# A change to a kernel

A Trainium2 kernel in raw Bass. Each change is traced through the code before it is run; then its result is given, and at the end why.

## The inputs

From the reference program:

~~~python
kernel_name = 'mk_adaln_ffn_d1_seqx_r4_26e5df'
_drawn_inputs = setup_inputs
def setup_inputs(seed: int=0):
    np.random.seed(seed)
    _w = jnp.asarray
    def _rec_inputs():
        import jax
        import jax.numpy as jnp
        _rk = jax.random.key(seed)
        x = -7.109e-05 + 0.9999 * jax.random.normal(jax.random.fold_in(_rk, 1), (128, 64, 1024), jnp.float32)
        _lenS = 64 - jax.random.randint(jax.random.fold_in(_rk, 7), (128,), 0, max(1, 64 // 4) + 1, jnp.int32)
        _lenS2 = 64 - jax.random.randint(jax.random.fold_in(_rk, 8), (128,), 0, max(1, 64 // 4) + 1, jnp.int32)
        itok_B_0_15 = jax.random.randint(jax.random.fold_in(_rk, 11), (128,), 0, 16, jnp.int32)
        return (x, itok_B_0_15)
    x, itok_B_0_15 = _rec_inputs()
    def _L0_cond_setup():
        import jax, jax.numpy as jnp
        import numpy as np
        B, C, T = (64, 64, 1024)
        S, D = (16, 64)
        key = jax.random.key(seed)
        k1, k2, k3 = jax.random.split(key, 3)
        x = jax.random.normal(k1, (B, C, T), dtype=jnp.float32)
        condition = jax.random.randint(k2, (B,), 0, S, dtype=jnp.int64)
        bound = float(np.sqrt(6.0 / C))
        weights = jax.random.uniform(k3, (S, C, D), dtype=jnp.float32, minval=-bound, maxval=bound)
        return {'x': x, 'condition': condition, 'weights': weights}
    _L0_cond_all = _L0_cond_setup()
    _L0_cond_in = {k: v for k, v in _L0_cond_all.items() if k in ('weights',)}
    del _L0_cond_all
    def _L0_ffn_setup():
        import jax, jax.numpy as jnp
        import numpy as np
        BATCH, TOK, DIM, OUT = (4, 512, 1024, 1024)
        E, R, TOP_K = (8, 16, 2)
        SCALING = 16.0 / R
        key = jax.random.key(seed)
        ks = jax.random.split(key, 6)
        return {'x': jax.random.normal(ks[0], (BATCH, TOK, DIM), dtype=jnp.float32), 'W_base': jax.random.normal(ks[1], (OUT, DIM), dtype=jnp.float32) / np.sqrt(DIM), 'b_base': jax.random.normal(ks[2], (OUT,), dtype=jnp.float32) * 0.01, 'W_gate': jax.random.normal(ks[3], (E, DIM), dtype=jnp.float32) * 0.01, 'A': jax.random.normal(ks[4], (E, R, DIM), dtype=jnp.float32) / np.sqrt(DIM), 'B': jax.random.normal(ks[5], (OUT, OUT // OUT * R * 0 + R), dtype=jnp.float32)[None].repeat(E, 0) * 0.0 + jax.random.normal(ks[5], (E, OUT, R), dtype=jnp.float32) * 0.02}
    _L0_ffn_all = _L0_ffn_setup()
    _L0_ffn_in = {k: v for k, v in _L0_ffn_all.items() if k in ('W_base', 'b_base', 'W_gate', 'A', 'B')}
    del _L0_ffn_all
    return {'x': x, 'itok_B_0_15': itok_B_0_15, 'L0_cond_weights': _L0_cond_in['weights'], 'L0_ffn_W_base': _L0_ffn_in['W_base'], 'L0_ffn_b_base': _L0_ffn_in['b_base'], 'L0_ffn_W_gate': _L0_ffn_in['W_gate'], 'L0_ffn_A': _L0_ffn_in['A'], 'L0_ffn_B': _L0_ffn_in['B']}
def setup_inputs(seed=0):
    import zlib
    import numpy as np
    out = dict(_drawn_inputs(seed))
    spreads = {}
    factors = {'L0_ffn_b_base': 8.0}
    for name, (base, spread) in spreads.items():
        noise = np.random.default_rng([zlib.crc32(name.encode()), seed]).standard_normal(out[name].shape)
        drawn = base * np.exp(spread * noise) if base else spread * noise
        out[name] = jnp.asarray(drawn.astype(out[name].dtype))
    for name, factor in factors.items():
        out[name] = (out[name] * factor).astype(out[name].dtype)
    return out
~~~

## The kernel

This version passes the check below. Parts that the changes do not touch are left out, as marked.

~~~python
from contextlib import ExitStack
import concourse.bass as bass
from concourse import mybir
F32 = mybir.dt.float32
F32R = mybir.dt.float32r
I32 = mybir.dt.int32
U32 = mybir.dt.uint32
BF16 = mybir.dt.bfloat16
ALU = mybir.AluOpType
ACT = mybir.ActivationFunctionType
P = 128
BANK = 512
BASE_COLS = [312, 448, 264]
L, Q, R = 0, 1, 2
B11, B21, B22, NT4, T1, T2, T3 = range(7)
A11, A12, A21, A22 = range(4)
WARM_UP = 10
def adaln_ffn(nc, x, x_t, cond, cond_w, w_t, b_t, b_base, out):
    ROWS, T = x.shape
    C, S, D = cond_w.shape
    ER, O = b_t.shape
    COLS = w_t.shape[1]
    HG = COLS - O
    E = HG - ER
    RANK = ER // E
    TILES = ROWS // P
    KT = T // P
    KH = KT // 2
    PAIRS = TILES // 2
    width = [n + HG * (c == L) for c, n in enumerate(BASE_COLS)]
    at = [sum(width[:c]) for c in range(3)]
    base_at = [sum(BASE_COLS[:c]) for c in range(3)]
    H_AT = BASE_COLS[L]
    L_AT = H_AT + ER
    NS = width[Q]
    assert C == D == P // 2 and ER == P and E == 8 and sum(BASE_COLS) == O and width[L] == NS <= BANK
    with ExitStack() as ctx:
        def sb(name, shape, dt=F32):
            return ctx.enter_context(nc.sbuf_tensor(name, shape, dt))
        def shared(name, other, shape):
            with nc.sbuf_tensor(name, shape, F32) as whole:
                pass
            return whole, sb(other, shape, F32R)
        def psum(name):
            return ctx.enter_context(nc.psum_tensor(name, [P, BANK], F32))
        def sem(name):
            return ctx.enter_context(nc.semaphore(name))
# ... lines 48 to 56 left out
        bias = sb("bias", [P, COLS])
        ident = sb("ident", [P, P])
        expert = sb("expert", [P, E])
        raw = [sb(f"raw{j}", [P, KH, P]) for j in range(4)]
# ... lines 61 to 64 left out
        mix = [sb(f"mix{t}", [P, 2, P], F32R) for t in range(2)]
        o_sb = [sb(f"o_sb{t}", [P, O]) for t in range(2)]
# ... lines 67 to 73 left out
        e = sb("e", [P, 1])
        den = sb("den", [P, 1])
        e_inv = sb("e_inv", [P, 1])
        eq0 = sb("eq0", [P, E])
        hw = sb("hw", [P, ER])
        hwt_hi = sb("hwt_hi", [P, P], F32R)
        hwt_lo = sb("hwt_lo", [P, P], F32R)
        ps_1 = psum("ps_1")
        ps_6 = psum("ps_6")
        ps_5 = psum("ps_5")
        ps_r = psum("ps_r")
        ps_out = [psum(f"ps_out{c}") for c in range(3)]
        ps_hwt = psum("ps_hwt")
        ps_expert, ps_eq1, ps_route = (ps_hwt[:, P + j * E:P + (j + 1) * E] for j in range(3))
        S2_AT, S3_AT, S1_AT = 0, 1, 2
        s2_hi, s2_lo, s2 = s_hi[S2_AT], s_lo[S2_AT], s_sum[S2_AT]
        s3_hi, s3_lo, s3 = s_hi[S3_AT], s_lo[S3_AT], s_sum[S3_AT]
        s1_hi, s1_lo, s1 = s_hi[S1_AT], s_lo[S1_AT], s_sum[S1_AT]
# ... lines 92 to 119 left out
        s_s_lo = {j: sem(f"S{j}_lo_ready") for j in (1, 2, 3, 4)}
        s_p = {j: sem(f"P{j}_summed") for j in (1, 2, 3, 4, 5, 6, 7)}
        s_r_sum = [sem(f"zR{t}_summed") for t in range(2)]
# ... lines 123 to 128 left out
        s_z_lo = [[sem(f"z{t}{c}_lo_ready") for c in range(3)] for t in range(2)]
        s_x_in = [sem(f"x_in{t}") for t in range(2)]
        s_seed = [sem(f"out{c}_seeded") for c in range(3)]
# ... lines 132 to 135 left out
        s_mixed = [[sem(f"mixed{t}{c}") for c in range(3)] for t in range(2)]
# ... lines 137 to 140 left out
        s_eq = sem("eq_ready")
        s_e = sem("exp_ready")
        s_den = sem("den_ready")
        s_e_inv = sem("e_inv_ready")
        s_route = sem("route_ready")
        s_hw = sem("hw_ready")
        s_hwt = sem("hwt_ready")
        s_hwt_hi = sem("hwt_hi_ready")
        s_hwt_lo = sem("hwt_lo_ready")
        s_out_mm = [[sem(f"out{t}{c}_summed") for c in range(3)] for t in range(2)]
        s_out = [[sem(f"out{t}{c}_ready") for c in range(3)] for t in range(2)]
        s_stored = [sem(f"stored{t}") for t in range(2)]
        def cols(c):
            return slice(at[c], at[c] + width[c])
        def base(c):
            return slice(base_at[c], base_at[c] + BASE_COLS[c])
        def ks(h):
            return slice(2 * h, 2 * h + 2)
        def as_f32(tile):
            return tile.bitcast(F32)
        def pairs(engine, first, step):
            first()
            with engine.Fori(2, PAIRS - 1) as p:
                step(p, False)
            step(PAIRS - 1, True)
        block = ctx.enter_context(nc.Block())
        @block.sync
        def _(sp):
            w_src = w_t.rearrange("(k p) n -> p k n", p=P)
            home = {"B11": (T1, 0, L), "B21": (NT4, 1, L), "B12": (T3, 0, Q), "B22": (T2, 1, Q)}
            def load_w(g):
                at_g, half, c = home[g]
                for h in range(2):
                    sp.dma_start(w_sum[:, at_g, ks(h), :],
                                 w_src[:, half * KH + 2 * h:half * KH + 2 * h + 2, cols(c)]).then_inc(s_w_in[g][h], 16)
            def load_r(j):
                sp.dma_start(r_raw[:, ks(j), :], w_src[:, ks(j), cols(R)]).then_inc(s_r_in[j], 16)
            def load_raw(p, j):
                tile, half = 2 * p + j // 2, j % 2
                src = x_t[tile] if isinstance(tile, int) else \
                    x_t[bass.ds(tile, 1)].rearrange("a p k r -> (a p) k r")
                sp.dma_start(raw[j][:], src[:, half * KH:(half + 1) * KH, :]).then_inc(s_raw_in[j], 16)
            def load_x(p, t):
                sp.dma_start(o_sb[t][:], x[bass.ds((2 * p + t) * P, P), :]).then_inc(s_x_in[t], 16)
            def store(p, t):
                sp.wait_ge(s_out[t][(Q, R)[t]], p + 1)
                sp.dma_start(out[bass.ds((2 * p + t) * P, P), :], o_sb[t][:]).then_inc(s_stored[t], 16)
            load_raw(0, A11)
            load_r(0)
# ... lines 190 to 212 left out
            def step(p, last, first=False):
                if first:
                    sp.wait_ge(s_a_lo[A11], 2)
                elif not last:
                    sp.wait_ge(s_s_sum[2], p - 1)
                if not last:
                    load_raw(p + 1, A11)
                store(p - 1, 0)
                if not last:
                    sp.wait_ge(s_a_lo[A21], p + 1)
                    load_raw(p + 1, A21)
                    sp.wait_ge(s_a_lo[A22], p + 1)
                    load_raw(p + 1, A22)
                sp.wait_ge(s_stored[0], 16 * p)
                load_x(p, 0)
                if first:
                    sp.wait_ge(s_a_lo[A12], 2)
                elif not last:
                    sp.wait_ge(s_s_lo[4], p - 1)
                if not last:
                    load_raw(p + 1, A12)
                store(p - 1, 1)
                sp.wait_ge(s_stored[1], 16 * p)
                load_x(p, 1)
# ... lines 237 to 244 left out
        def _(pool):
# ... lines 246 to 253 left out
            def a_rest(p, j):
                pool.wait_ge(s_a_hi[j], p + 1)
                pool.tensor_tensor(a_lo[j][:], raw[j][:], as_f32(a_hi[j][:]), ALU.subtract).then_inc(s_a_lo[j], 1)
            def s_rest(p, j, whole, hi, lo):
                pool.wait_ge(s_s_hi[j], p - 1)
                pool.tensor_tensor(lo[:], whole, as_f32(hi[:]), ALU.subtract).then_inc(s_s_lo[j], 1)
            def sum_s1(p, early=False):
                pool.wait_ge(s_raw_in[A21], 16 * p + 16)
                pool.wait_ge(s_raw_in[A22], 16 * p + 16)
                if not early:
                    pool.wait_ge(s_p[5], p)
                pool.tensor_tensor(s1[:], raw[A21][:], raw[A22][:], ALU.add).then_inc(s_s_sum[1], 1)
# ... lines 266 to 277 left out
            def sum_s4(p):
                pool.wait_ge(s_s_sum[2], p - 1)
                pool.wait_ge(s_a_lo[A12], p + 1)
                pool.tensor_tensor(raw[A12][:], raw[A12][:], s2[:], ALU.subtract).then_inc(s_s_sum[4], 1)
            def fetch_mix(p, t):
                for b in range(2):
                    c = pool.value_load(cond_sb[0:1, bass.ds(p * 4 + t * 2 + b, 1)], min_val=0, max_val=S - 1)
                    part = slice(b * C, (b + 1) * C)
                    if b == 1:
                        pool.wait_ge(s_mix_half[t], p + 1)
                    pool.tensor_copy(mix[t][part, :, b * D:(b + 1) * D],
                                     table[part, bass.ds(c, 1), :, :].rearrange("p a h d -> p (a h) d"))\
                        .then_inc((s_mix_half, s_mix)[b][t], 1)
                pool.wait_ge(s_mix[t], p + 1)
# ... lines 292 to 297 left out
            def prepare(p):
                a_rest(p, A11)
                a_rest(p, A12)
                sum_s3(p)
                sum_s1(p)
                s_rest(p, 3, s3[:], s3_hi, s3_lo)
                sum_s2(p)
                sum_s4(p)
                s_rest(p, 2, s2[:], s2_hi, s2_lo)
                s_rest(p, 1, s1[:], s1_hi, s1_lo)
# ... lines 308 to 311 left out
            def first():
                pool.wait_ge(s_mixed[0][Q], 1)
                fetch_mix(1, 0)
                pool.wait_ge(s_mixed[1][R], 1)
                fetch_mix(1, 1)
                sum_s3(2, True)
                sum_s1(2, True)
                a_rest(2, A11)
                a_rest(2, A12)
                sum_s2(2, True)
                sum_s4(2)
                s_rest(2, 3, s3[:], s3_hi, s3_lo)
                s_rest(2, 2, s2[:], s2_hi, s2_lo)
                s_rest(2, 1, s1[:], s1_hi, s1_lo)
            def step(p, last):
                a_rest(p, A21)
                a_rest(p, A22)
                pool.wait_ge(s_mixed[0][Q], p)
                fetch_mix(p, 0)
                pool.wait_ge(s_mixed[1][R], p)
                fetch_mix(p, 1)
                s_rest(p, 4, raw[A12][:], s2_hi, s2_lo)
                if not last:
                    prepare(p + 1)
            pairs(pool, first, step)
        @block.scalar
        def _(act):
            act.dma_start(cond_sb[:], cond).then_inc(s_cond_in, 16)
            act.wait_ge(s_one, 1)
            act.activation(e[:], one[:, 0:1], ACT.Exp).then_inc(s_warm, 1)
            def a_top(p, j):
                act.wait_ge(s_raw_in[j], 16 * p + 16)
                act.copy(a_hi[j][:], raw[j][:]).then_inc(s_a_hi[j], 1)
            def sum_top(p, j, whole, hi):
                act.wait_ge(s_s_sum[j], p - 1)
                act.copy(hi[:], whole).then_inc(s_s_hi[j], 1)
            def r_top(j):
                act.wait_ge(s_r_in[j], 16)
                act.copy(r_hi[:, ks(j), :], r_raw[:, ks(j), :]).then_inc(s_r_hi, 1)
            def w_top(g, to, at_g, h):
                act.wait_ge(s_w_in[g][h], 16)
                act.copy(w_hi[:, to, ks(h), :], w_sum[:, at_g, ks(h), :]).then_inc(s_w0_hi[g], 1)
            def t_top(t, at_g):
                act.wait_ge(s_t_sum[t], 1)
                act.copy(w_hi[:, at_g], w_sum[:, at_g]).then_inc(s_t_hi[t], 1)
            def z_top(t, c, whole):
                act.copy(z_hi[t][:, cols(c)], whole).then_inc(s_z_hi[t][c], 1)
            def added_top(p, t, c):
                act.wait_ge(s_z_sum[t, c], p - 1)
                z_top(t, c, z_sum[t][:, cols(c)])
            def seed(p, t, c, first=False):
                if not first:
                    act.wait_ge(s_out[1 - t][c], p + t)
                act.copy(ps_out[c][:, 0:width[c]], bias[:, cols(c)]).then_inc(s_seed[c], 1)
            def exps(i):
                act.wait_ge(s_top, i + 1)
                act.activation(e[:], top[:, 0:1], ACT.Exp, bias=top[:, 1:2], scale=-1.0).then_inc(s_e, 1)
            def hwt_top(i):
                act.wait_ge(s_hwt, i + 1)
                act.copy(hwt_hi[:], ps_hwt[:, 0:P]).then_inc(s_hwt_hi, 1)
            a_top(0, A11)
            r_top(0)
            a_top(0, A21)
            r_top(1)
            for h in range(2):
# ... lines 377 to 381 left out
            for h in range(2):
                w_top("B21", B21, NT4, h)
            act.wait_ge(s_r_sum[0], 1)
            z_top(0, R, ps_r[:, 0:width[R]])
            act.wait_ge(s_r_sum[1], 1)
            z_top(1, R, ps_5[:, 0:width[R]])
            act.wait_ge(s_table_in, 32)
            act.copy(table[:, :, 0, :], table_raw[:]).then_inc(s_table_hi, 1)
            for h in range(2):
                w_top("B12", T3, T3, h)
# ... lines 392 to 402 left out
            seed(0, 0, Q, True)
            act.wait_ge(s_b_in, 16)
            act.copy(b_hi[:], b_raw[:]).then_inc(s_b_hi, 1)
            exps(0)
            act.wait_ge(s_q_half, 1)
            a_top(1, A11)
            hwt_top(0)
            act.wait_ge(s_p[3], 1)
            z_top(0, Q, ps_5[:, 0:NS])
            a_top(1, A12)
            act.wait_ge(s_p[5], 1)
            z_top(1, Q, ps_r[:, 0:NS])
            seed(0, 1, L)
# ... lines 416 to 418 left out
            a_top(1, A21)
            a_top(1, A22)
            exps(1)
            def first():
                act.wait_ge(s_p[2], 2)
                z_top(0, L, ps_1[:, 0:NS])
                hwt_top(1)
                t_top(1, T1)
                seed(1, 0, L)
                seed(1, 0, Q)
                seed(1, 0, R)
                act.wait_ge(s_p[7], 2)
                t_top(2, T2)
                exps(2)
                act.wait_ge(s_p[3], 2)
                z_top(0, Q, ps_6[:, 0:NS])
                t_top(3, T3)
                act.wait_ge(s_r_sum[0], 2)
                z_top(0, R, ps_r[:, 0:width[R]])
                hwt_top(2)
                t_top(4, NT4)
                a_top(2, A11)
                a_top(2, A12)
                act.wait_ge(s_p[5], 2)
                z_top(1, Q, ps_5[:, 0:NS])
                sum_top(2, 3, s3[:], s3_hi)
                sum_top(2, 2, s2[:], s2_hi)
                sum_top(2, 1, s1[:], s1_hi)
                seed(1, 1, L)
                act.wait_ge(s_p[4], 2)
                z_top(1, L, ps_1[:, 0:NS])
                seed(1, 1, R)
                seed(1, 1, Q)
                act.wait_ge(s_r_sum[1], 2)
                z_top(1, R, ps_r[:, 0:width[R]])
                exps(3)
                a_top(2, A21)
                a_top(2, A22)
            def step(p, last):
                act.wait_ge(s_p[1], p + 1)
                act.copy(z_sum[1][:, cols(L)], ps_1[:, 0:NS]).then_inc(s_p1_out, 1)
                hwt_top(2 * p - 1)
                act.wait_ge(s_p[6], p + 1)
                sum_top(p, 4, raw[A12][:], s2_hi)
                act.wait_ge(s_p[2], p + 1)
                z_top(0, L, ps_1[:, 0:NS])
                seed(p, 0, L)
                act.wait_ge(s_r_sum[0], p + 1)
                z_top(0, R, ps_r[:, 0:width[R]])
                seed(p, 0, R)
                seed(p, 0, Q)
                if not last:
                    a_top(p + 1, A11)
                exps(2 * p)
                if not last:
                    a_top(p + 1, A12)
                    sum_top(p + 1, 3, s3[:], s3_hi)
                added_top(p, 1, Q)
                if not last:
                    sum_top(p + 1, 1, s1[:], s1_hi)
                added_top(p, 1, L)
                hwt_top(2 * p)
                added_top(p, 0, Q)
                seed(p, 1, L)
                if last:
                    seed(p, 1, R)
                    exps(2 * p + 1)
                    seed(p, 1, Q)
                    return
                sum_top(p + 1, 2, s2[:], s2_hi)
                exps(2 * p + 1)
                act.wait_ge(s_r_sum[1], p + 1)
                z_top(1, R, ps_r[:, 0:width[R]])
                seed(p, 1, R)
                seed(p, 1, Q)
                a_top(p + 1, A21)
                a_top(p + 1, A22)
            pairs(act, first, step)
            hwt_top(TILES - 1)
            act.wait_ge(s_r_sum[1], PAIRS)
            z_top(1, R, ps_r[:, 0:width[R]])
        @block.vector
        def _(dve):
            dve.memset(zeros[:], 0.0).then_inc(s_zeros, 1)
            dve.memset(one[:], 1.0).then_inc(s_one, 1)
            dve.memset(bias[:, H_AT:L_AT + E], 0.0).then_inc(s_bias_clear, 1)
            def r_rest(j):
                dve.wait_ge(s_r_hi, j + 1)
                dve.tensor_tensor(r_lo[:, ks(j), :], r_raw[:, ks(j), :], as_f32(r_hi[:, ks(j), :]),
                                  ALU.subtract).then_inc(s_r_lo, 1)
            def w_rest(g, hi, lo, at_g, h):
                dve.wait_ge(s_w0_hi[g], h + 1)
                dve.tensor_tensor(w_target(lo)[:, ks(h), :], w_sum[:, at_g, ks(h), :],
                                  as_f32(w_hi[:, hi, ks(h), :]), ALU.subtract).then_inc(s_w0_lo[g], 1)
            def w_target(lo):
                return w_hi[:, T2] if lo is None else w_lo[:, lo]
            def t_sum(t, to, one_at, other_at):
                dve.tensor_tensor(w_sum[:, to], w_sum[:, one_at], w_sum[:, other_at],
                                  ALU.subtract).then_inc(s_t_sum[t], 1)
            def t_rest(t, at_g):
                dve.wait_ge(s_t_hi[t], 1)
                dve.tensor_tensor(w_lo[:, at_g], w_sum[:, at_g], as_f32(w_hi[:, at_g]),
                                  ALU.subtract).then_inc(s_t_lo[t], 1)
            def z_rest(p, t, c, whole):
                dve.wait_ge(s_z_hi[t][c], p + 1)
                dve.tensor_tensor(z_lo[t][:, cols(c)], whole, as_f32(z_hi[t][:, cols(c)]),
                                  ALU.subtract).then_inc(s_z_lo[t][c], 1)
            def added_rest(p, t, c):
                z_rest(p, t, c, z_sum[t][:, cols(c)])
            def add(bank, other, to):
                return dve.tensor_tensor(to, bank[:, 0:NS], other, ALU.add)
            p1 = z_sum[1][:, cols(L)]
            u2 = z_sum[0][:, cols(Q)]
            u3 = z_sum[1][:, cols(Q)]
            def hwt_rest(i):
                dve.wait_ge(s_hwt_hi, i + 1)
                dve.tensor_tensor(hwt_lo[:], ps_hwt[:, 0:P], as_f32(hwt_hi[:]), ALU.subtract).then_inc(s_hwt_lo, 1)
            def output(p, t, c):
                dve.wait_ge(s_x_in[t], 16 * p + 16)
                dve.wait_ge(s_out_mm[t][c], p + 1)
                dve.tensor_tensor(o_sb[t][:, base(c)], ps_out[c][:, 0:BASE_COLS[c]], o_sb[t][:, base(c)],
                                  ALU.add).then_inc(s_out[t][c], 1)
            def rank_experts(p, t):
                i = 2 * p + t
                h, logits = ps_out[L][:, H_AT:L_AT], ps_out[L][:, L_AT:L_AT + E]
                dve.wait_ge(s_mixed[t][L], p + 1)
                dve.tensor_copy(h_sb[:, 0:ER // 2], h[:, 0:ER // 2]).then_inc(s_h, 1)
                dve.max(top[:], logits).then_inc(s_top, 1)
                dve.wait_ge(s_top, i + 1)
                dve.tensor_copy(h_sb[:, ER // 2:], h[:, ER // 2:]).then_inc(s_h, 1)
                dve.max_index(top_at[:], top[:], logits).then_inc(s_top_at, 1)
                dve.wait_ge(s_top_at, i + 1)
                for eq, j in ((eq0[:], 0), (ps_eq1, 1)):
                    dve.tensor_tensor(eq, ps_expert, top_at[:, j:j + 1].to_broadcast([P, E]),
                                      ALU.is_equal).then_inc(s_eq, 1)
            def weigh_experts(p, t):
                i = 2 * p + t
                dve.wait_ge(s_e, i + 1)
                dve.tensor_scalar(den[:], e[:], 1.0, None, ALU.add).then_inc(s_den, 1)
                dve.wait_ge(s_eq, 2 * i + 2)
                dve.scalar_tensor_tensor(ps_route, ps_eq1, e[:], eq0[:],
                                         ALU.mult, ALU.add).then_inc(s_route, 1)
                dve.wait_ge(s_den, i + 1)
                dve.reciprocal(e_inv[:], den[:]).then_inc(s_e_inv, 1)
                dve.wait_ge(s_h, 2 * i + 2)
                dve.wait_ge(s_route, i + 1)
                dve.wait_ge(s_e_inv, i + 1)
                dve.scalar_tensor_tensor(hw[:].rearrange("p (e r) -> p e r", e=E),
                                         h_sb[:].rearrange("p (e r) -> p e r", e=E), e_inv[:],
                                         ps_route.unsqueeze(2).to_broadcast([P, E, RANK]),
                                         ALU.mult, ALU.mult).then_inc(s_hw, 1)
            for j in range(2):
                r_rest(j)
# ... lines 572 to 582 left out
            dve.tensor_tensor(table[:, :, 1, :], table_raw[:], as_f32(table[:, :, 0, :]),
                              ALU.subtract).then_inc(s_table_lo, 1)
            z_rest(0, 0, L, ps_1[:, 0:NS])
            w_rest("B22", B22, B22, T2, 0)
# ... lines 587 to 606 left out
            def first():
                z_rest(1, 0, L, ps_1[:, 0:NS])
                hwt_rest(1)
                dve.wait_ge(s_t_sum[1], 1)
                dve.wait_ge(s_t_sum[3], 1)
                dve.wait_ge(s_w0_lo["B22"], 2)
                t_sum(2, T2, T2, T1)
                for c in (L, Q, R):
                    output(0, 1, c)
                dve.wait_ge(s_t_sum[2], 1)
                dve.wait_ge(s_w0_lo["B21"], 2)
                t_sum(4, NT4, NT4, T2)
                rank_experts(1, 0)
                weigh_experts(1, 0)
                t_rest(1, T1)
                z_rest(1, 0, Q, ps_6[:, 0:NS])
                dve.wait_ge(s_t_sum[4], 1)
                t_rest(2, T2)
                z_rest(1, 0, R, ps_r[:, 0:width[R]])
                hwt_rest(2)
                dve.wait_ge(s_t_sum[3], 1)
                t_rest(3, T3)
                z_rest(1, 1, Q, ps_5[:, 0:NS])
                for c in (L, R, Q):
                    output(1, 0, c)
                t_rest(4, NT4)
                z_rest(1, 1, L, ps_1[:, 0:NS])
                z_rest(1, 1, R, ps_r[:, 0:width[R]])
                rank_experts(1, 1)
                weigh_experts(1, 1)
            def step(p, last):
                dve.wait_ge(s_p1_out, p - 1)
                dve.wait_ge(s_p[6], p + 1)
                add(ps_6, p1, u2).then_inc(s_u2, 1)
                hwt_rest(2 * p - 1)
                output(p - 1, 1, L)
                z_rest(p, 0, L, ps_1[:, 0:NS])
                output(p - 1, 1, Q)
                output(p - 1, 1, R)
                z_rest(p, 0, R, ps_r[:, 0:width[R]])
                rank_experts(p, 0)
                dve.wait_ge(s_p[7], p + 1)
                add(ps_6, p1, u3).then_inc(s_u3, 1)
                weigh_experts(p, 0)
                dve.wait_ge(s_p[5], p + 1)
                dve.wait_ge(s_u3, p - 1)
                add(ps_5, u3, u3).then_inc(s_z_sum[1, Q], 1)
                added_rest(p, 1, Q)
                dve.wait_ge(s_p[4], p + 1)
                add(ps_6, p1, p1).then_inc(s_z_sum[1, L], 1)
                added_rest(p, 1, L)
                hwt_rest(2 * p)
                dve.wait_ge(s_p[3], p + 1)
                dve.wait_ge(s_u2, p - 1)
                add(ps_5, u2, u2).then_inc(s_z_sum[0, Q], 1)
                output(p, 0, L)
                added_rest(p, 0, Q)
                output(p, 0, R)
                rank_experts(p, 1)
                if last:
                    weigh_experts(p, 1)
                    output(p, 0, Q)
                    return
                z_rest(p, 1, R, ps_r[:, 0:width[R]])
                output(p, 0, Q)
                weigh_experts(p, 1)
            pairs(dve, first, step)
            hwt_rest(TILES - 1)
            z_rest(PAIRS - 1, 1, R, ps_r[:, 0:width[R]])
            for c in (L, Q, R):
                output(PAIRS - 1, 1, c)
        @block.tensor
        def _(pe):
            def product(bank, hi, lo, u_hi, u_lo, opens, closes, goes_on=False, halfway=None):
                for k in range(KH):
                    if k == KH // 2 and halfway:
                        halfway()
                    for q, (a, w) in enumerate(((hi, u_hi), (hi, u_lo), (lo, u_hi))):
                        mm = pe.matmul(bank[:, 0:w.shape[-1]], a[:, k, :], w[:, k, :],
                                       start=(opens and k == 0 and q == 0),
                                       stop=(closes and k == KH - 1 and q == 2), skip_group_check=goes_on)
                return mm
            def strassen(bank, hi, lo, g, opens, halfway=None):
                return product(bank, hi, lo, w_hi[:, g], w_lo[:, g], opens, True, not opens, halfway)
            def plain_r(bank, t, half, opens, closes):
                part = slice(half * KH, (half + 1) * KH)
                return product(bank, a_hi[2 * t + half], a_lo[2 * t + half], r_hi[:, part], r_lo[:, part],
                               opens, closes)
            def mix_chunk(p, t, c):
                pe.wait_ge(s_z_lo[t][c], p + 1)
                pe.wait_ge(s_mix[t], p + 1)
                pe.wait_ge(s_seed[c], 2 * p + t + 1)
                for q, (m, z) in enumerate(((0, z_hi), (0, z_lo), (1, z_hi))):
                    mm = pe.matmul(ps_out[c][:, 0:width[c]], mix[t][:, m, :], z[t][:, cols(c)],
                                   start=False, stop=(q == 2), skip_group_check=True)
                mm.then_inc(s_mixed[t][c], 1)
            def turn_hw(i):
                pe.wait_ge(s_hw, i + 1)
                pe.transpose(ps_hwt[:, 0:P], hw[:], ident[:]).then_inc(s_hwt, 1)
            def lora(t, c):
                for q, (h, b) in enumerate(((hwt_hi, b_hi), (hwt_hi, b_lo), (hwt_lo, b_hi))):
                    mm = pe.matmul(ps_out[c][:, 0:BASE_COLS[c]], h[:], b[:, base(c)], start=False,
                                   stop=(q == 2), skip_group_check=True)
                mm.then_inc(s_out_mm[t][c], 1)
            pe.wait_ge(s_zeros, 1)
            for j in range(WARM_UP):
                pe.matmul(ps_out[j % 3][:], zeros[:, 0:P], zeros[:], start=True, stop=True).then_inc(s_opened, 1)
            def first_r(bank, t, piece):
                half, j = piece // 2, piece % 2
                if j == 0:
# ... lines 717 to 724 left out
                return mm
            def first_q(bank, t, half, g, halfway=None):
                u_hi, u_lo = {"B11": (w_hi[:, B11], w_lo[:, B11]), "B21": (w_hi[:, B21], w_lo[:, B21]),
                              "B12": (w_hi[:, T3], w_hi[:, T2]), "B22": (w_hi[:, B22], w_lo[:, B22])}[g]
# ... lines 729 to 739 left out
            HH, HL, LH = range(3)
            def first_kind(bank, t, j, kind, u_hi, u_lo, n):
                u, v = ((a_hi, u_hi), (a_hi, u_lo), (a_lo, u_hi))[kind]
                for k in range(2 * j, 2 * j + 2):
# ... lines 744 to 746 left out
            def r_kind(t, j, kind):
                return first_kind((ps_r, ps_5)[t], t, j, kind, r_hi, r_lo, width[R])
            def b11_kind(t, j, kind):
                return first_kind((ps_1, ps_6)[t], t, j, kind, w_hi[:, B11], w_lo[:, B11], NS)
# ... lines 751 to 793 left out
            pe.wait_ge(s_ident, 1)
            first_q(ps_r, 1, 1, "B22", lambda: turn_hw(0)).then_inc(s_p[5], 1)
            pe.wait_ge(s_b_lo, 1)
            pe.wait_ge(s_hwt_lo, 1)
            lora(0, L)
            lora(0, R)
# ... lines 800 to 802 left out
            def first():
                pe.wait_ge(s_a_lo[A11], 2)
                first_q(ps_1, 0, 0, "B11").then_inc(s_p[1], 1)
                mix_chunk(0, 1, Q)
                mix_chunk(0, 1, R)
                pe.wait_ge(s_a_lo[A12], 2)
                first_q(ps_1, 0, 1, "B21").then_inc(s_p[2], 1)
                turn_hw(1)
                first_q(ps_6, 0, 0, "B12")
                pe.wait_ge(s_hwt_lo, 2)
                for c in (L, Q, R):
                    lora(1, c)
                pe.wait_ge(s_a_lo[A21], 2)
                first_q(ps_5, 1, 0, "B12").then_inc(s_p[7], 1)
                mix_chunk(1, 0, L)
                first_q(ps_6, 0, 1, "B22").then_inc(s_p[3], 1)
                plain_r(ps_r, 0, 0, True, False)
                plain_r(ps_r, 0, 1, False, True).then_inc(s_r_sum[0], 1)
                turn_hw(2)
                mix_chunk(1, 0, Q)
                pe.wait_ge(s_a_lo[A22], 2)
                first_q(ps_5, 1, 1, "B22").then_inc(s_p[5], 1)
                mix_chunk(1, 0, R)
                pe.wait_ge(s_hwt_lo, 3)
                for c in (L, R, Q):
                    lora(0, c)
                first_q(ps_1, 1, 0, "B11").then_inc(s_p[6], 1)
                first_q(ps_1, 1, 1, "B21").then_inc(s_p[4], 1)
                pe.wait_ge(s_z_lo[0][R], 2)
                plain_r(ps_r, 1, 0, True, False)
                plain_r(ps_r, 1, 1, False, True).then_inc(s_r_sum[1], 1)
                mix_chunk(1, 1, L)
                for t in (1, 2, 3, 4):
                    pe.wait_ge(s_t_lo[t], 1)
            def step(p, last):
                pe.wait_ge(s_a_lo[A11], p + 1)
                strassen(ps_1, a_hi[A11], a_lo[A11], B11, True).then_inc(s_p[1], 1)
                mix_chunk(p - 1, 1, Q)
                mix_chunk(p - 1, 1, R)
                pe.wait_ge(s_s_lo[2], p - 1)
                strassen(ps_6, s2_hi, s2_lo, T2, True).then_inc(s_p[6], 1)
                turn_hw(2 * p - 1)
                pe.wait_ge(s_p1_out, p - 1)
                pe.wait_ge(s_a_lo[A12], p + 1)
                strassen(ps_1, a_hi[A12], a_lo[A12], B21, False).then_inc(s_p[2], 1)
                pe.wait_ge(s_hwt_lo, 2 * p)
                lora(1, L)
                lora(1, Q)
                lora(1, R)
                plain_r(ps_r, 0, 0, True, False)
                plain_r(ps_r, 0, 1, False, True).then_inc(s_r_sum[0], 1)
                mix_chunk(p, 0, L)
                pe.wait_ge(s_s_lo[3], p - 1)
                pe.wait_ge(s_u2, p - 1)
                strassen(ps_6, s3_hi, s3_lo, T3, False).then_inc(s_p[7], 1)
                pe.wait_ge(s_s_lo[1], p - 1)
                strassen(ps_5, s1_hi, s1_lo, T1, True).then_inc(s_p[5], 1)
                mix_chunk(p, 0, R)
                pe.wait_ge(s_a_lo[A22], p + 1)
                pe.wait_ge(s_u3, p - 1)
                strassen(ps_6, a_hi[A22], a_lo[A22], NT4, False).then_inc(s_p[4], 1)
                pe.wait_ge(s_s_lo[4], p - 1)
                pe.wait_ge(s_z_sum[1, Q], p - 1)
                strassen(ps_5, s2_hi, s2_lo, B22, False, lambda: turn_hw(2 * p)).then_inc(s_p[3], 1)
                pe.wait_ge(s_hwt_lo, 2 * p + 1)
                lora(0, L)
                lora(0, R)
                pe.wait_ge(s_a_lo[A21], p + 1)
                plain_r(ps_r, 1, 0, True, False)
                mix_chunk(p, 1, L)
                if not last:
                    plain_r(ps_r, 1, 1, False, True).then_inc(s_r_sum[1], 1)
                mix_chunk(p, 0, Q)
                lora(0, Q)
            pairs(pe, first, step)
            p = PAIRS - 1
            plain_r(ps_r, 1, 1, False, True).then_inc(s_r_sum[1], 1)
            turn_hw(2 * p + 1)
            mix_chunk(p, 1, Q)
            pe.wait_ge(s_hwt_lo, 2 * p + 2)
            lora(1, L)
            lora(1, Q)
            mix_chunk(p, 1, R)
            lora(1, R)
def kernel(x, itok_B_0_15, L0_cond_weights, L0_ffn_W_base, L0_ffn_b_base, L0_ffn_W_gate, L0_ffn_A, L0_ffn_B):
    import numpy as np
    import concourse.bacc as bacc
    from concourse.bass_utils import run_bass_kernel_spmd
    batches, channels, t = x.shape
    experts, rank, _ = L0_ffn_A.shape
    o = L0_ffn_W_base.shape[0]
    rows = np.reshape(x, (batches * channels, t))
    n0 = BASE_COLS[0]
    w_rows = [L0_ffn_W_base[:n0], np.reshape(L0_ffn_A, (experts * rank, t)), L0_ffn_W_gate, L0_ffn_W_base[n0:]]
    arrays = {
        "x": rows,
        "x_t": np.transpose(np.reshape(rows, (-1, P, t // P, P)), (0, 3, 2, 1)),
        "cond": np.reshape(itok_B_0_15, (1, batches)),
        "cond_w": np.transpose(L0_cond_weights, (1, 0, 2)),
        "w_t": np.transpose(np.concatenate(w_rows)),
        "b_t": np.reshape(np.transpose(L0_ffn_B, (0, 2, 1)), (experts * rank, o)),
        "b_base": np.reshape(L0_ffn_b_base, (1, o)),
    }
    nc = bacc.Bacc("TRN2", target_bir_lowering=False, num_devices=1)
    ins, args = {}, []
    for name, a in arrays.items():
        a = np.ascontiguousarray(a)
        ins[f"in_{name}"] = a
        args.append(nc.dram_tensor(f"in_{name}", a.shape, mybir.dt.from_np(a.dtype), kind="ExternalInput").ap())
    out = nc.dram_tensor("out_x", (batches * channels, o), F32, kind="ExternalOutput").ap()
    adaln_ffn(nc, *args, out)
    r = run_bass_kernel_spmd(nc, [ins], core_ids=[0])
    return np.reshape(r.results[0]["out_x"], (batches, channels, o))
~~~

## The check

Each version is built for the chip and then run in the instruction-level simulator with its race detector on. The run must end, and the outputs must be finite and agree with the reference within bounds. A version can fail by a data race, a semaphore race, a deadlock, NaN or inf, wrong values, a read of memory that it has not written, or a refusal by the build. The simulator fills memory that was never written with NaN and refuses most reads of bytes that still belong to an earlier tile. The race detector takes semaphore waits and drains, with what follows from them, as order. Queue order serves between TensorE's matmuls and transposes, except in the row-tile case below; on another engine it does not order a compute instruction's write after an earlier compute instruction's read, whatever the distance. It also counts as data races, when nothing orders them, two engines on one PSUM bank and 32-partition quadrant, reads included; two matmuls from different row tiles of one tiling mode into one bank and quadrant; and two Pool instructions in which different Q7 cores both read or both write the same 16 partitions, the cores being counted from each operand's start partition. A wait on an engine's compute instruction covers its earlier compute instructions. Most reads of SBUF or PSUM bytes last written under another tensor's name are refused, padding included.

## Change 1, to the kernel above

~~~diff
--- before.py
+++ after.py
@@ -14,6 +14,8 @@
 L, Q, R = 0, 1, 2
 B11, B21, B22, NT4, T1, T2, T3 = range(7)
 A11, A12, A21, A22 = range(4)
+TURN = 32
+BLOCKS = (P // TURN) ** 2
 WARM_UP = 10
 def adaln_ffn(nc, x, x_t, cond, cond_w, w_t, b_t, b_base, out):
     ROWS, T = x.shape
@@ -77,7 +79,7 @@
         eq0 = sb("eq0", [P, E])
         hw = sb("hw", [P, ER])
         hwt_hi = sb("hwt_hi", [P, P], F32R)
-        hwt_lo = sb("hwt_lo", [P, P], F32R)
+        hwt_sum, hwt_lo = shared("hwt_sum", "hwt_lo", [P, P])
         ps_1 = psum("ps_1")
         ps_6 = psum("ps_6")
         ps_5 = psum("ps_5")
@@ -144,7 +146,8 @@
         s_e_inv = sem("e_inv_ready")
         s_route = sem("route_ready")
         s_hw = sem("hw_ready")
-        s_hwt = sem("hwt_ready")
+        s_hwt = sem("hwt_in_psum")
+        s_turned = sem("hwt_blocks_turned")
         s_hwt_hi = sem("hwt_hi_ready")
         s_hwt_lo = sem("hwt_lo_ready")
         s_out_mm = [[sem(f"out{t}{c}_summed") for c in range(3)] for t in range(2)]
@@ -328,9 +331,9 @@
                 a_rest(p, A22)
                 pool.wait_ge(s_mixed[0][Q], p)
                 fetch_mix(p, 0)
+                s_rest(p, 4, raw[A12][:], s2_hi, s2_lo)
                 pool.wait_ge(s_mixed[1][R], p)
                 fetch_mix(p, 1)
-                s_rest(p, 4, raw[A12][:], s2_hi, s2_lo)
                 if not last:
                     prepare(p + 1)
             pairs(pool, first, step)
@@ -367,7 +370,10 @@
                 act.wait_ge(s_top, i + 1)
                 act.activation(e[:], top[:, 0:1], ACT.Exp, bias=top[:, 1:2], scale=-1.0).then_inc(s_e, 1)
             def hwt_top(i):
-                act.wait_ge(s_hwt, i + 1)
+                act.wait_ge(s_turned, BLOCKS * (i - 2))
+                act.copy(hwt_hi[:], hwt_sum[:]).then_inc(s_hwt_hi, 1)
+            def pe_hwt_top(n):
+                act.wait_ge(s_hwt, n)
                 act.copy(hwt_hi[:], ps_hwt[:, 0:P]).then_inc(s_hwt_hi, 1)
             a_top(0, A11)
             r_top(0)
@@ -406,7 +412,7 @@
             exps(0)
             act.wait_ge(s_q_half, 1)
             a_top(1, A11)
-            hwt_top(0)
+            pe_hwt_top(1)
             act.wait_ge(s_p[3], 1)
             z_top(0, Q, ps_5[:, 0:NS])
             a_top(1, A12)
@@ -422,7 +428,7 @@
             def first():
                 act.wait_ge(s_p[2], 2)
                 z_top(0, L, ps_1[:, 0:NS])
-                hwt_top(1)
+                pe_hwt_top(2)
                 t_top(1, T1)
                 seed(1, 0, L)
                 seed(1, 0, Q)
@@ -435,7 +441,7 @@
                 t_top(3, T3)
                 act.wait_ge(s_r_sum[0], 2)
                 z_top(0, R, ps_r[:, 0:width[R]])
-                hwt_top(2)
+                pe_hwt_top(3)
                 t_top(4, NT4)
                 a_top(2, A11)
                 a_top(2, A12)
@@ -451,52 +457,59 @@
                 seed(1, 1, Q)
                 act.wait_ge(s_r_sum[1], 2)
                 z_top(1, R, ps_r[:, 0:width[R]])
-                exps(3)
                 a_top(2, A21)
                 a_top(2, A22)
             def step(p, last):
                 act.wait_ge(s_p[1], p + 1)
+                act.wait_ge(s_mixed[1][L], p)
                 act.copy(z_sum[1][:, cols(L)], ps_1[:, 0:NS]).then_inc(s_p1_out, 1)
-                hwt_top(2 * p - 1)
+                exps(2 * p - 1)
                 act.wait_ge(s_p[6], p + 1)
                 sum_top(p, 4, raw[A12][:], s2_hi)
+                hwt_top(2 * p - 1)
                 act.wait_ge(s_p[2], p + 1)
                 z_top(0, L, ps_1[:, 0:NS])
-                seed(p, 0, L)
                 act.wait_ge(s_r_sum[0], p + 1)
                 z_top(0, R, ps_r[:, 0:width[R]])
+                if not last:
+                    a_top(p + 1, A11)
+                seed(p, 0, L)
+                if not last:
+                    a_top(p + 1, A12)
                 seed(p, 0, R)
                 seed(p, 0, Q)
-                if not last:
-                    a_top(p + 1, A11)
                 exps(2 * p)
-                if not last:
-                    a_top(p + 1, A12)
-                    sum_top(p + 1, 3, s3[:], s3_hi)
+                if last:
+                    finish(p)
+                    return
+                sum_top(p + 1, 3, s3[:], s3_hi)
                 added_top(p, 1, Q)
-                if not last:
-                    sum_top(p + 1, 1, s1[:], s1_hi)
+                sum_top(p + 1, 1, s1[:], s1_hi)
                 added_top(p, 1, L)
                 hwt_top(2 * p)
                 added_top(p, 0, Q)
-                seed(p, 1, L)
-                if last:
-                    seed(p, 1, R)
-                    exps(2 * p + 1)
-                    seed(p, 1, Q)
-                    return
                 sum_top(p + 1, 2, s2[:], s2_hi)
-                exps(2 * p + 1)
                 act.wait_ge(s_r_sum[1], p + 1)
                 z_top(1, R, ps_r[:, 0:width[R]])
+                a_top(p + 1, A21)
+                a_top(p + 1, A22)
+                seed(p, 1, L)
                 seed(p, 1, R)
                 seed(p, 1, Q)
-                a_top(p + 1, A21)
-                a_top(p + 1, A22)
+            def finish(p):
+                act.wait_ge(s_z_lo[0][L], p + 1)
+                act.copy(ps_1[:, 0:NS], bias[:, cols(Q)]).then_inc(s_seed[Q], 1)
+                added_top(p, 1, Q)
+                added_top(p, 1, L)
+                act.copy(ps_6[:, 0:NS], bias[:, cols(L)]).then_inc(s_seed[L], 1)
+                pe_hwt_top(4)
+                added_top(p, 0, Q)
+                exps(2 * p + 1)
+                seed(p, 1, R)
+                act.wait_ge(s_r_sum[1], p + 1)
+                z_top(1, R, ps_r[:, 0:width[R]])
+                pe_hwt_top(5)
             pairs(act, first, step)
-            hwt_top(TILES - 1)
-            act.wait_ge(s_r_sum[1], PAIRS)
-            z_top(1, R, ps_r[:, 0:width[R]])
         @block.vector
         def _(dve):
             dve.memset(zeros[:], 0.0).then_inc(s_zeros, 1)
@@ -530,17 +543,23 @@
             p1 = z_sum[1][:, cols(L)]
             u2 = z_sum[0][:, cols(Q)]
             u3 = z_sum[1][:, cols(Q)]
-            def hwt_rest(i):
+            def turn_hw(i, parts=range(P // TURN)):
+                dve.wait_ge(s_hw, i + 1)
+                for c in parts:
+                    for r in range(P // TURN):
+                        dve.transpose(hwt_sum[c * TURN:(c + 1) * TURN, r * TURN:(r + 1) * TURN],
+                                      hw[r * TURN:(r + 1) * TURN, c * TURN:(c + 1) * TURN]).then_inc(s_turned, 1)
+            def hwt_rest(i, whole=ps_hwt[:, 0:P]):
                 dve.wait_ge(s_hwt_hi, i + 1)
-                dve.tensor_tensor(hwt_lo[:], ps_hwt[:, 0:P], as_f32(hwt_hi[:]), ALU.subtract).then_inc(s_hwt_lo, 1)
-            def output(p, t, c):
+                dve.tensor_tensor(hwt_lo[:], whole, as_f32(hwt_hi[:]), ALU.subtract).then_inc(s_hwt_lo, 1)
+            def output(p, t, c, bank=None):
                 dve.wait_ge(s_x_in[t], 16 * p + 16)
                 dve.wait_ge(s_out_mm[t][c], p + 1)
-                dve.tensor_tensor(o_sb[t][:, base(c)], ps_out[c][:, 0:BASE_COLS[c]], o_sb[t][:, base(c)],
+                dve.tensor_tensor(o_sb[t][:, base(c)], (bank or ps_out[c])[:, 0:BASE_COLS[c]], o_sb[t][:, base(c)],
                                   ALU.add).then_inc(s_out[t][c], 1)
-            def rank_experts(p, t):
+            def rank_experts(p, t, bank=ps_out[L]):
                 i = 2 * p + t
-                h, logits = ps_out[L][:, H_AT:L_AT], ps_out[L][:, L_AT:L_AT + E]
+                h, logits = bank[:, H_AT:L_AT], bank[:, L_AT:L_AT + E]
                 dve.wait_ge(s_mixed[t][L], p + 1)
                 dve.tensor_copy(h_sb[:, 0:ER // 2], h[:, 0:ER // 2]).then_inc(s_h, 1)
                 dve.max(top[:], logits).then_inc(s_top, 1)
@@ -632,49 +651,65 @@
                 t_rest(4, NT4)
                 z_rest(1, 1, L, ps_1[:, 0:NS])
                 z_rest(1, 1, R, ps_r[:, 0:width[R]])
-                rank_experts(1, 1)
-                weigh_experts(1, 1)
             def step(p, last):
+                rank_experts(p - 1, 1)
+                weigh_experts(p - 1, 1)
+                turn_hw(2 * p - 1)
                 dve.wait_ge(s_p1_out, p - 1)
                 dve.wait_ge(s_p[6], p + 1)
                 add(ps_6, p1, u2).then_inc(s_u2, 1)
-                hwt_rest(2 * p - 1)
+                hwt_rest(2 * p - 1, hwt_sum[:])
+                z_rest(p, 0, L, ps_1[:, 0:NS])
+                z_rest(p, 0, R, ps_r[:, 0:width[R]])
                 output(p - 1, 1, L)
-                z_rest(p, 0, L, ps_1[:, 0:NS])
                 output(p - 1, 1, Q)
                 output(p - 1, 1, R)
-                z_rest(p, 0, R, ps_r[:, 0:width[R]])
-                rank_experts(p, 0)
                 dve.wait_ge(s_p[7], p + 1)
                 add(ps_6, p1, u3).then_inc(s_u3, 1)
+                rank_experts(p, 0)
                 weigh_experts(p, 0)
+                if not last:
+                    turn_hw(2 * p, (0,))
                 dve.wait_ge(s_p[5], p + 1)
                 dve.wait_ge(s_u3, p - 1)
                 add(ps_5, u3, u3).then_inc(s_z_sum[1, Q], 1)
+                if not last:
+                    turn_hw(2 * p, (1,))
                 added_rest(p, 1, Q)
+                if not last:
+                    turn_hw(2 * p, (2,))
                 dve.wait_ge(s_p[4], p + 1)
                 add(ps_6, p1, p1).then_inc(s_z_sum[1, L], 1)
+                if not last:
+                    turn_hw(2 * p, (3,))
                 added_rest(p, 1, L)
-                hwt_rest(2 * p)
+                if not last:
+                    hwt_rest(2 * p, hwt_sum[:])
                 dve.wait_ge(s_p[3], p + 1)
                 dve.wait_ge(s_u2, p - 1)
                 add(ps_5, u2, u2).then_inc(s_z_sum[0, Q], 1)
+                if last:
+                    finish(p)
+                    return
+                added_rest(p, 0, Q)
+                z_rest(p, 1, R, ps_r[:, 0:width[R]])
                 output(p, 0, L)
+                output(p, 0, R)
+                output(p, 0, Q)
+            def finish(p):
+                hwt_rest(2 * p)
+                rank_experts(p, 1, ps_6)
                 added_rest(p, 0, Q)
+                weigh_experts(p, 1)
+                output(p, 0, L)
                 output(p, 0, R)
-                rank_experts(p, 1)
-                if last:
-                    weigh_experts(p, 1)
-                    output(p, 0, Q)
-                    return
                 z_rest(p, 1, R, ps_r[:, 0:width[R]])
+                hwt_rest(2 * p + 1)
                 output(p, 0, Q)
-                weigh_experts(p, 1)
+                output(p, 1, L, ps_6)
+                output(p, 1, Q, ps_1)
+                output(p, 1, R)
             pairs(dve, first, step)
-            hwt_rest(TILES - 1)
-            z_rest(PAIRS - 1, 1, R, ps_r[:, 0:width[R]])
-            for c in (L, Q, R):
-                output(PAIRS - 1, 1, c)
         @block.tensor
         def _(pe):
             def product(bank, hi, lo, u_hi, u_lo, opens, closes, goes_on=False, halfway=None):
@@ -692,20 +727,20 @@
                 part = slice(half * KH, (half + 1) * KH)
                 return product(bank, a_hi[2 * t + half], a_lo[2 * t + half], r_hi[:, part], r_lo[:, part],
                                opens, closes)
-            def mix_chunk(p, t, c):
+            def mix_chunk(p, t, c, bank=None):
                 pe.wait_ge(s_z_lo[t][c], p + 1)
                 pe.wait_ge(s_mix[t], p + 1)
                 pe.wait_ge(s_seed[c], 2 * p + t + 1)
                 for q, (m, z) in enumerate(((0, z_hi), (0, z_lo), (1, z_hi))):
-                    mm = pe.matmul(ps_out[c][:, 0:width[c]], mix[t][:, m, :], z[t][:, cols(c)],
+                    mm = pe.matmul((bank or ps_out[c])[:, 0:width[c]], mix[t][:, m, :], z[t][:, cols(c)],
                                    start=False, stop=(q == 2), skip_group_check=True)
                 mm.then_inc(s_mixed[t][c], 1)
             def turn_hw(i):
                 pe.wait_ge(s_hw, i + 1)
                 pe.transpose(ps_hwt[:, 0:P], hw[:], ident[:]).then_inc(s_hwt, 1)
-            def lora(t, c):
+            def lora(t, c, bank=None):
                 for q, (h, b) in enumerate(((hwt_hi, b_hi), (hwt_hi, b_lo), (hwt_lo, b_hi))):
-                    mm = pe.matmul(ps_out[c][:, 0:BASE_COLS[c]], h[:], b[:, base(c)], start=False,
+                    mm = pe.matmul((bank or ps_out[c])[:, 0:BASE_COLS[c]], h[:], b[:, base(c)], start=False,
                                    stop=(q == 2), skip_group_check=True)
                 mm.then_inc(s_out_mm[t][c], 1)
             pe.wait_ge(s_zeros, 1)
@@ -831,30 +866,29 @@
                 pe.wait_ge(s_z_lo[0][R], 2)
                 plain_r(ps_r, 1, 0, True, False)
                 plain_r(ps_r, 1, 1, False, True).then_inc(s_r_sum[1], 1)
-                mix_chunk(1, 1, L)
                 for t in (1, 2, 3, 4):
                     pe.wait_ge(s_t_lo[t], 1)
             def step(p, last):
                 pe.wait_ge(s_a_lo[A11], p + 1)
                 strassen(ps_1, a_hi[A11], a_lo[A11], B11, True).then_inc(s_p[1], 1)
+                mix_chunk(p - 1, 1, L)
+                pe.wait_ge(s_s_lo[2], p - 1)
+                strassen(ps_6, s2_hi, s2_lo, T2, True).then_inc(s_p[6], 1)
                 mix_chunk(p - 1, 1, Q)
                 mix_chunk(p - 1, 1, R)
-                pe.wait_ge(s_s_lo[2], p - 1)
-                strassen(ps_6, s2_hi, s2_lo, T2, True).then_inc(s_p[6], 1)
-                turn_hw(2 * p - 1)
                 pe.wait_ge(s_p1_out, p - 1)
                 pe.wait_ge(s_a_lo[A12], p + 1)
                 strassen(ps_1, a_hi[A12], a_lo[A12], B21, False).then_inc(s_p[2], 1)
+                plain_r(ps_r, 0, 0, True, False)
+                plain_r(ps_r, 0, 1, False, True).then_inc(s_r_sum[0], 1)
                 pe.wait_ge(s_hwt_lo, 2 * p)
                 lora(1, L)
                 lora(1, Q)
                 lora(1, R)
-                plain_r(ps_r, 0, 0, True, False)
-                plain_r(ps_r, 0, 1, False, True).then_inc(s_r_sum[0], 1)
-                mix_chunk(p, 0, L)
                 pe.wait_ge(s_s_lo[3], p - 1)
                 pe.wait_ge(s_u2, p - 1)
                 strassen(ps_6, s3_hi, s3_lo, T3, False).then_inc(s_p[7], 1)
+                mix_chunk(p, 0, L)
                 pe.wait_ge(s_s_lo[1], p - 1)
                 strassen(ps_5, s1_hi, s1_lo, T1, True).then_inc(s_p[5], 1)
                 mix_chunk(p, 0, R)
@@ -863,25 +897,31 @@
                 strassen(ps_6, a_hi[A22], a_lo[A22], NT4, False).then_inc(s_p[4], 1)
                 pe.wait_ge(s_s_lo[4], p - 1)
                 pe.wait_ge(s_z_sum[1, Q], p - 1)
-                strassen(ps_5, s2_hi, s2_lo, B22, False, lambda: turn_hw(2 * p)).then_inc(s_p[3], 1)
-                pe.wait_ge(s_hwt_lo, 2 * p + 1)
-                lora(0, L)
-                lora(0, R)
+                if last:
+                    strassen(ps_5, s2_hi, s2_lo, B22, False, lambda: turn_hw(2 * p)).then_inc(s_p[3], 1)
+                    mix_chunk(p, 1, L, ps_6)
+                    pe.wait_ge(s_hwt_lo, 2 * p + 1)
+                    lora(0, L)
+                    lora(0, R)
+                else:
+                    strassen(ps_5, s2_hi, s2_lo, B22, False).then_inc(s_p[3], 1)
                 pe.wait_ge(s_a_lo[A21], p + 1)
                 plain_r(ps_r, 1, 0, True, False)
-                mix_chunk(p, 1, L)
-                if not last:
-                    plain_r(ps_r, 1, 1, False, True).then_inc(s_r_sum[1], 1)
+                plain_r(ps_r, 1, 1, False, True).then_inc(s_r_sum[1], 1)
+                if last:
+                    turn_hw(2 * p + 1)
                 mix_chunk(p, 0, Q)
+                if not last:
+                    pe.wait_ge(s_hwt_lo, 2 * p + 1)
+                    lora(0, L)
+                    lora(0, R)
                 lora(0, Q)
             pairs(pe, first, step)
             p = PAIRS - 1
-            plain_r(ps_r, 1, 1, False, True).then_inc(s_r_sum[1], 1)
-            turn_hw(2 * p + 1)
-            mix_chunk(p, 1, Q)
+            mix_chunk(p, 1, Q, ps_1)
             pe.wait_ge(s_hwt_lo, 2 * p + 2)
-            lora(1, L)
-            lora(1, Q)
+            lora(1, L, ps_6)
+            lora(1, Q, ps_1)
             mix_chunk(p, 1, R)
             lora(1, R)
 def kernel(x, itok_B_0_15, L0_cond_weights, L0_ffn_W_base, L0_ffn_b_base, L0_ffn_W_gate, L0_ffn_A, L0_ffn_B):
~~~

### Trace

1. The hunks, in order.
 - Constants `TURN = 32` and `BLOCKS = 16` are added.
 - `hwt_sum` and `hwt_lo` now lie on the same bytes, [128,128] at 4 bytes, with no growth.
 - Semaphore `s_turned` is added and `s_hwt` is renamed.
 - Pool: `s_rest(p, 4, ...)` moves before the `s_mixed[1][R]` wait.
 - ACT: `hwt_top` reads `hwt_sum` after `s_turned`, and `pe_hwt_top(n)` reads `ps_hwt` after `s_hwt`. The step is reordered, and `finish` seeds `ps_1` and `ps_6`.
 - DVE: a 16-block `turn_hw` is added, `rank_experts(p - 1, 1)` moves into the next step, and `finish` is added.
 - PE: the mixes and loras are reordered. The last pair keeps PE transposes and puts tile 1's L and Q chunks in `ps_6` and `ps_1`.

2. Sizes: 128 × 64 rows / 128 gives TILES = 64 and PAIRS = 32. The loop runs p = 2..30, and the last step is p = 31.

3. Do the `s_turned` counts fit? Tile 3 is turned first (p = 2), giving 16, and `hwt_top(3)` waits for 16*(3-2) = 16. Tile 4 gives 32 from its four parts and tile 5 gives 48, against waits of 32 and 48. In the last step tile 61 gives 59*16 = 944, and the wait is 16*59 = 944. All increments come from DVE. The counts match.

4. Are the transposes legal and fully written? Each is a 32×32 block, SBUF to SBUF, with one tensor input. The Trainium skill gives VectorE transposes in 32×32 blocks. Block (r, c) of `hw` goes to block (c, r) of `hwt_sum`, so the 16 blocks give a full transpose and cover all 128×128. ACT and `hwt_rest` read them as `hwt_sum`, the name under which they were written. `hwt_rest` then writes `hwt_lo` in place and PE reads `hwt_lo`. The names agree.

5. Can the blocks overwrite `hwt_lo` while PE reads it, in the loop? Before `turn_hw(2 * p - 1)`, DVE passed `output(p-1, 0, Q)`, which waits `s_out_mm[0][Q]` at p, the last tile-0 lora. Before `turn_hw(2 * p, (0,))` it passed all three `output(p - 1, 1, ...)`. For p = 2, `first` has `output(1, 0, c)`. ACT's write of `hwt_hi` waits for turns issued after those waits. Closed for p = 2..30.

6. Is `hw` rewritten while transposes read it? `weigh_experts(p, 0)` follows `hwt_rest(2 * p - 1, ...)`, which waits `s_hwt_hi`. ACT raised that after `s_turned` was complete, so the reads are covered. The next `weigh_experts(p - 1, 1)` likewise follows `hwt_rest(2 * p, ...)`. Closed.

7. Does the moved Pool `s_rest(p, 4)` deadlock? It waits `s_s_hi[4]`, from ACT's `sum_top(p, 4)`, which waits `s_p[6]` at p+1. PE reaches T2 after `mix_chunk(p - 1, 1, L)`. That chunk needs only `s_z_lo[1][L]` = p, `s_mix[1]` = p and `s_seed[L]` = 2p, all from the previous step. `s2_lo` is then free, because T2 has finished. Closed.

8. Does the added ACT wait `s_mixed[1][L]` >= p hang? The same mix supplies it, before PE waits on `s_p1_out`. For p = 2 the mix of pair 1 raises it to 2. It also protects `z_sum[1]` L if those bytes are shared with `z_lo`. Those declarations are left out. Closed.

9. Are the accumulating banks free when reused? `ps_6`'s T2 follows `mix_chunk(p-1, 1, L)`, which waited for `added_rest`, later than the `add(ps_6, p1, p1)` read. `ps_r`'s second opening follows `mix_chunk(p, 0, R)`, which waits `s_z_lo[0][R]`. `ps_5` opens after the previous `mix_chunk(p-1, 0, Q)`. Closed.

10. Are the last seeds safe? `ps_1` is written by ACT after `s_z_lo[0][L]` >= 32, so DVE's `z_rest` has read it. `ps_6` is written after `added_top(p, 1, L)`, which saw `s_z_sum[1, L]` at 30, after NT4 and the DVE read. Both banks are 448 wide for L and Q. The seed counts reach 64, as `2 * p + t + 1` asks. The Strassen writes left `has_written` set, so the mixes accumulate. Closed.

11. Is bank `ps_hwt` conflict-free? In the loop only DVE uses it, in `ps_expert`, `ps_eq1` and `ps_route`. In the last step PE's `turn_hw(62)` waits for `s_hw` = 63, and DVE next touches the bank in `hwt_rest(62)`, after `s_hwt_hi`. `turn_hw(63)` waits for `s_hw` = 64. `s_hwt` counts 3 in the early part, then 4 and 5, as `pe_hwt_top(4)` and `(5)` ask. Closed.

12. Does the last step hang? DVE `rank_experts(31, 1, ps_6)` needs the `ps_6` mix, which ACT has seeded. `weigh_experts(31, 1)` needs `exps(63)`, placed before ACT's `seed(31, 1, R)`, and that seed needs `output(31, 0, R)`. PE's lora(0, R) precedes. No cycle appears.

13. Are `hwt_hi` and `hwt_lo` of tile 62 still being read when tile 63's values are written? For `pe_hwt_top(4)` the question closes: `turn_hw(62)` follows all `lora(1, ...)` on PE, and matmuls complete in order. For `pe_hwt_top(5)` the PE order is: `lora(0, L)`, `lora(0, R)`, two `plain_r`, `turn_hw(2 * p + 1)`, `mix_chunk(p, 0, Q)`, `lora(0, Q)`. The transpose raises `s_hwt` to 5 before `lora(0, Q)`, which reads `hwt_hi` twice and `hwt_lo` once. The old code transposed tile 63 after `lora(0, Q)`.

14. Does another ACT wait cover that lora? Before `pe_hwt_top(5)`, ACT waits on `s_z_sum[0, Q]`, `s_top`, `s_out[0][R]` (through `seed(p, 1, R)`), `s_r_sum[1]` = 32 and `s_hwt` = 5. `s_out[0][R]` follows `lora(0, R)`, and `s_r_sum[1]` follows `plain_r`. Both lie before `lora(0, Q)`. Nothing carries `s_out_mm[0][Q]` = 32.

15. Does DVE have one? `hwt_rest(2 * p + 1)` writes `hwt_lo` before `output(p, 0, Q)`, the only wait on `s_out_mm[0][Q]`. Its earlier waits cover L and R only. So DVE's write of `hwt_lo` is unordered with the read too. PE's `s_hwt_lo` >= 63 at `lora(0, L)` gives only the forward direction.

16. Forecast. ACT's `act.copy(hwt_hi[:], ps_hwt[:, 0:P])` for tile 63 and PE's `lora(0, Q)` for tile 62 touch `hwt_hi` with no order, and `hwt_lo` has the same fault. This holds on every schedule as a missing order. Finite wrong values would only be a timing-dependent consequence. No earlier hang or refusal was found in the printed lines, so a data race in the last pair is expected first.

Verdict before the run: it fails with a data race (chance of passing: 5 in 100).

### Result

The version failed with a data race.

~~~text
PsumBankConflict: PSUM bank conflict (core 0): PE WRITE(ps_1) and the earlier Activation READ(ps_1) both use PSUM bank 0, partitions 0-31, and nothing orders them: the earlier instruction is Activation instruction #60 and engine PE is only synchronized with Activation instructions through #55.
Prior Instruction I-746 : ACT TensorCopy wait:S[P4_summed]>=2 out=[dt.float32r@z_hi1_set:[[1160, 128], [1, 448]]] in=[dt.float32@ps_1_set:[[512, 128], [1, 448]]]  update:S[z10_hi_ready]++1
Current Instruction I-1794 :  PE Matmult wait:S[a0_lo_ready]>=R[PE_tmp_1791] out=[dt.float32@ps_1_set:[[512, 128], [1, 448]]] in=[dt.float32r@w_hi_set:[[12544, 128], [1, 448]], dt.float32r@a_hi0_set:[[512, 128], [1, 128]]] start_tensor_calc=True stop_tensor_calc=False tile_size=(128, 128) tile_position=(0, 0) 
~~~

## Trying a fix

The message sets ACT I-746, which reads `ps_1` after `P4_summed` >= 2, against PE I-1794, which opens `ps_1`. They are `z_top(1, L, ps_1[:, 0:NS])` in ACT's `first` and the B11 `strassen` of step p = 2. PE is synchronized with ACT only through #55, and the read is #60. The deleted `mix_chunk(1, 1, L)` in PE's `first` waited for `s_z_lo[1][L]` >= 2; it now runs after B11. DVE's `z_rest(1, 1, L, ps_1[:, 0:NS])` is unordered too. A repair has to restore that wait before the opening; later steps read `ps_6` for this chunk, so the end of `first` suffices. Steps 13 to 15 find the separate `hwt_hi` and `hwt_lo` race: the transpose of tile 63 has to follow `lora(0, Q)`.

~~~diff
--- before.py
+++ after.py
@@ -867,4 +867,5 @@
                 plain_r(ps_r, 1, 0, True, False)
                 plain_r(ps_r, 1, 1, False, True).then_inc(s_r_sum[1], 1)
+                pe.wait_ge(s_z_lo[1][L], 2)
                 for t in (1, 2, 3, 4):
                     pe.wait_ge(s_t_lo[t], 1)
@@ -909,6 +910,4 @@
                 plain_r(ps_r, 1, 0, True, False)
                 plain_r(ps_r, 1, 1, False, True).then_inc(s_r_sum[1], 1)
-                if last:
-                    turn_hw(2 * p + 1)
                 mix_chunk(p, 0, Q)
                 if not last:
@@ -919,4 +918,5 @@
             pairs(pe, first, step)
             p = PAIRS - 1
+            turn_hw(2 * p + 1)
             mix_chunk(p, 1, Q, ps_1)
             pe.wait_ge(s_hwt_lo, 2 * p + 2)
~~~

`s_z_lo[1][L]` at 2 follows both reads of `ps_1`, and neither needs a later PE instruction, so the wait cannot hang. The moved transpose makes `s_hwt` = 5 cover `lora(0, Q)`; ACT's copy and then DVE's `hwt_rest(63)` follow it. `lora(0, Q)` needs nothing of tile 63. No count changes. The remaining risk is a fault hidden by the first one, above all in left-out lines; the other printed banks and shared tiles appear ordered. Chance of passing: 82 in 100.

The patched version passed the check.

The pass confirms that no missing order is left that the check counts; the patched version was not run on a chip. Both edits went in together, so neither is proven alone. The wait cures the first fault and adds no more order than the original had. Moving the last transpose behind `lora(0, Q)` takes back its early issue, ahead of `mix_chunk(p, 0, Q)` and that lora, which the change had introduced. No further place shows in the printed lines.

## Why change 1 failed

The deciding rule comes from the check: two engines on one PSUM bank and quadrant need an order, reads included. Before the change, the wait inside `mix_chunk(1, 1, L)`, issued before step p = 2, supplied it. From p = 3, `mix_chunk(p - 1, 0, L)` covers the last readers. The Trainium skill's PSUM page says that the hardware does not arbitrate: an overlap raises `PSUM_COLLISION` and can give wrong data, and whether the accesses meet depends on timing.

The trace in hindsight. The data race was forecast, but by another cause than the one reported; steps 13 to 15 decided the forecast. Step 9 is false: "Are the accumulating banks free when reused? ... Closed." `ps_1` was never tested there, and at p = 2 it is not free. Its `ps_5` reason, "opens after the previous `mix_chunk(p-1, 0, Q)`", also fails at p = 2: that mix precedes the `z_rest(1, 1, Q, ...)` read, which `mix_chunk(p - 1, 1, Q)` inside step 2 covers. Step 16 is false in "a data race in the last pair is expected first"; the first is at p = 2.

The `hwt_hi` and `hwt_lo` fault of the last pair stands by the code, but no run reported it. The patched version lacks it, since PE's `turn_hw(2 * p + 1)` follows `lora(0, Q)`. Step 8 left open whether `z_sum[1]` shares bytes with `z_lo`; the result does not settle that.

To carry over. When a change moves a matmul chunk past the opening of a PSUM bank, list the waits that move with it. Then find, for every bank opened in the first loop trip, the wait that covers its last readers in the prologue.
